# A change to a kernel

A Trainium2 kernel in raw Bass. Each change is traced through the code before it is run; then its result is given, and at the end why.

## The inputs

From the reference program:

~~~python
kernel_name = 'mk_dlrm_tower_d1_rec_r8_4d5736'
~~~

The reference program's inputs, by name, type and shape:

~~~text
dense_ctx: float32 [512, 16]
ids: int32 [512, 32]
tbl_0: float32 [1250, 256]
tbl_1: float32 [1000, 256]
tbl_2: float32 [1000, 256]
tbl_3: float32 [1250, 256]
tbl_4: float32 [1250, 256]
tbl_5: float32 [1000, 256]
tbl_6: float32 [1000, 256]
tbl_7: float32 [12500, 256]
tbl_8: float32 [1000, 256]
tbl_9: float32 [1000, 256]
tbl_10: float32 [1250, 256]
tbl_11: float32 [12500, 256]
tbl_12: float32 [1000, 256]
tbl_13: float32 [1000, 256]
tbl_14: float32 [1250, 256]
tbl_15: float32 [1000, 256]
tbl_16: float32 [1250, 256]
tbl_17: float32 [1250, 256]
tbl_18: float32 [12500, 256]
tbl_19: float32 [1000, 256]
tbl_20: float32 [1000, 256]
tbl_21: float32 [1250, 256]
tbl_22: float32 [1250, 256]
tbl_23: float32 [1000, 256]
tbl_24: float32 [1000, 256]
tbl_25: float32 [1000, 256]
tbl_26: float32 [12500, 256]
tbl_27: float32 [1000, 256]
tbl_28: float32 [12500, 256]
tbl_29: float32 [1250, 256]
tbl_30: float32 [12500, 256]
tbl_31: float32 [1250, 256]
W_top1: float32 [512, 512]
b_top1: float32 [512]
W_top2: float32 [512, 256]
b_top2: float32 [256]
W_top3: float32 [256, 1]
~~~

## The kernel

This version passes the check below.

~~~python
from contextlib import ExitStack
import concourse.bass as bass
from concourse import mybir
P = 128
F = 32
D = 256
B = 512
DENSE = 16
H1, H2 = 512, 256
KD = D // P
FH = 4
HOT_ROWS = 1000
HP, HC = 125, 8
HH = HC // 2
UNIT = 32
FS = P // UNIT
SLOTS = F // FS
PAIRS = SLOTS // 2
TILE = 128
TILES = B // TILE
UNITS = TILE // UNIT
HOT_B = B - TILE
EX = P // F
GROUPS = UNIT // EX
QJ = F // EX
N1, N2 = H1 // P, H2 // P
HI, LO = 0, 1
def dlrm_program(nc, tables, row_ids, row_base, hot_ids, hot_row_number, dense_t, identity,
                 w1, w1_dense, b1, w2, b2, w3, y):
    f32, f32r, i32 = mybir.dt.float32, mybir.dt.float32r, mybir.dt.int32
    ACT = mybir.ActivationFunctionType
    ALU = mybir.AluOpType
    with ExitStack() as ctx:
        def sb(name, shape, dt=f32):
            return ctx.enter_context(nc.sbuf_tensor(name, shape, dt))
        def ps(name, shape):
            return ctx.enter_context(nc.psum_tensor(name, shape, f32))
        def sem(name):
            return ctx.enter_context(nc.semaphore(name))
        ids_sb = sb("ids_sb", [P, TILES * UNITS * SLOTS], i32)
        base_sb = sb("base_sb", [P, TILES * UNITS * SLOTS], i32)
        row_idx = sb("row_idx", [P, TILES * UNITS * SLOTS], i32)
        tile_idx = sb("tile_idx", [P, UNITS * SLOTS], i32)
        hot_ids_sb = sb("hot_ids_sb", [HP, FH, HOT_B], i32)
        hot_row_sb = sb("hot_row_sb", [HP, HC])
        one_hot = sb("one_hot", [HP, 2, HC, HOT_B], f32r)
        hot_table = sb("hot_table", [HP, 2, 2, HC, D], f32r)
        hot_t = sb("hot_t", [P, KD, HOT_B, FH])
        ident = sb("ident", [P, P])
        emb = sb("emb", [P, UNITS * SLOTS, D])
        emb_t = sb("emb_t", [P, 2, 2, KD, UNIT, F], f32r)
        feat = sb("feat", [P, QJ, B])
        dense_sb = sb("dense_sb", [DENSE, B])
        w1_sb = sb("w1_sb", [P, QJ, H1])
        w1_dense_sb = sb("w1_dense_sb", [DENSE, H1])
        w2_sb = sb("w2_sb", [P, N1, H2])
        w3_sb = sb("w3_sb", [P, N2])
        b1_sb = sb("b1_sb", [P, N1])
        b2_sb = sb("b2_sb", [P, N2])
        h1 = sb("h1", [P, N1, TILE])
        h2 = sb("h2", [P, N2, TILE])
        y_sb = sb("y_sb", [1, B])
        def staged(f, half):
            words = HH * D
            place = w1_sb[0:HP, :, :].rearrange("p a b -> p (a b)")
            return place[:, (f % 2 * 2 + half) * words:(f % 2 * 2 + half + 1) * words]
        def hot_part(f, half, part):
            return hot_table[:, f % 2, part, half * HH:(half + 1) * HH, :].rearrange("p k d -> p (k d)")
        tr_ps = [ps(f"tr_ps{i}", [P, KD, UNIT, 2 * FS]) for i in range(2)]
        dots_ps = ps("dots_ps", [P, GROUPS, 2, P])
        top_ps = [ps(f"top_ps{i}", [P, 4, TILE]) for i in range(2)]
        def hot_ps(c):
            return top_ps[c][:, 0:HOT_B // TILE, :].rearrange("p a b -> p (a b)")
        ids_loaded = sem("ids_loaded")
        hot_row_loaded = sem("hot_row_loaded")
        hot_ids_loaded = [sem(f"hot_ids_loaded{f}") for f in range(FH)]
        table_loaded = [[sem(f"table_loaded{f}_{half}") for half in range(2)] for f in range(FH)]
        ident_loaded = sem("ident_loaded")
        biases_loaded = sem("biases_loaded")
        weights_loaded = sem("weights_loaded")
        idx_based = sem("idx_based")
        idx_ready = sem("idx_ready")
        units_begun = sem("units_begun")
        gathered = [[sem(f"gathered{u}_{p}") for p in range(PAIRS)] for u in range(UNITS)]
        one_hot_ready = sem("one_hot_ready")
        hi_split = sem("hi_split")
        lo_split = sem("lo_split")
        hot_done = sem("hot_done")
        hot_copied = sem("hot_copied")
        transposed = sem("transposed")
        pair_hi = sem("pair_hi")
        pair_lo = sem("pair_lo")
        hot_hi = sem("hot_hi")
        hot_lo = sem("hot_lo")
        dots_done = sem("dots_done")
        hi_lo_out = sem("hi_lo_out")
        extracted = sem("extracted")
        l1_done = sem("l1_done")
        h1_ready = sem("h1_ready")
        l2_done = sem("l2_done")
        h2_ready = sem("h2_ready")
        l3_done = sem("l3_done")
        y_ready = sem("y_ready")
        y_stored = sem("y_stored")
        WEIGHT_LOADS = 4 + QJ
        block = ctx.enter_context(nc.Block())
        @block.sync
        def _(sp):
            sp.dma_start(ids_sb[:], row_ids).then_inc(ids_loaded, 16)
            sp.dma_start(base_sb[:], row_base).then_inc(ids_loaded, 16)
            sp.dma_start(hot_row_sb[:], hot_row_number).then_inc(hot_row_loaded, 16)
            for f in range(FH):
                if f < 2:
                    sp.dma_start(hot_ids_sb[:, f, :], hot_ids[f].partition_broadcast(HP)).then_inc(hot_ids_loaded[f], 16)
            for f in range(FH):
                if f >= 2:
                    sp.dma_start(hot_ids_sb[:, f, :], hot_ids[f].partition_broadcast(HP)).then_inc(hot_ids_loaded[f], 16)
                    sp.wait_ge(lo_split, 2 * (f - 1))
                first_row = tables.shape[0] - (FH - f) * HOT_ROWS
                table = tables[first_row:first_row + HOT_ROWS, :].rearrange("(p h k) d -> h p (k d)", h=2, k=HH)
                for half in range(2):
                    if f > 0:
                        sp.wait_ge(transposed, (f - 1) * PAIRS + half + 2)
                    sp.dma_start(staged(f, half), table[half]).then_inc(table_loaded[f][half], 16)
                if f == 0:
                    sp.dma_start(ident[:], identity).then_inc(ident_loaded, 16)
            sp.dma_start(dense_sb[:], dense_t).then_inc(weights_loaded, 16)
            sp.dma_start(w1_dense_sb[:], w1_dense).then_inc(weights_loaded, 16)
            sp.dma_start(w2_sb[:], w2).then_inc(weights_loaded, 16)
            sp.dma_start(w3_sb[:], w3).then_inc(weights_loaded, 16)
            sp.dma_start(b1_sb[:], b1).then_inc(biases_loaded, 16)
            sp.dma_start(b2_sb[:], b2).then_inc(biases_loaded, 16)
            sp.wait_ge(lo_split, 2 * FH)
            for j in range(QJ):
                sp.wait_ge(transposed, (UNITS - 1) * PAIRS + 1 + j // 2)
                sp.dma_start(w1_sb[:, j, :], w1[:, j, :]).then_inc(weights_loaded, 16)
            sp.wait_ge(y_ready, TILES)
            sp.dma_start(y, y_sb[:]).then_inc(y_stored, 16)
            sp.wait_ge(y_stored, 16)
        @block.gpsimd
        def _(pool):
            def gather_tile(t, t_first):
                for u in range(UNITS):
                    pool.wait_ge(idx_ready, t * UNITS + u + 1)
                    if not t_first:
                        pool.wait_ge(transposed, ((t - 1) * UNITS + u + 1) * PAIRS)
                    pool.sem_inc(units_begun, 1)
                    for s in range(SLOTS if t_first else SLOTS - 1):
                        slot = u * SLOTS + s
                        nc.gpsimd.indirect_dma_start(
                            emb[:, slot, :], None, tables,
                            bass.IndirectOffsetOnAxis(tile_idx[:, slot:slot + 1], 0),
                        ).then_inc(gathered[u][s // 2], 16)
            gather_tile(0, True)
            for t in range(1, TILES):
                gather_tile(t, False)
        @block.tensor
        def _(pe):
            def select_hot(f, c):
                if c == 0:
                    pe.wait_ge(one_hot_ready, f + 1)
                if f > 0:
                    pe.wait_ge(hot_copied, (f - 1) * KD + c + 1)
                for half in range(2):
                    if c == 0:
                        pe.wait_ge(lo_split, 2 * f + half + 1)
                    for part in (HI, LO):
                        for k in range(half * HH, (half + 1) * HH):
                            last = nc.tensor.matmul(hot_ps(c), hot_table[:, f % 2, part, k, c * P:(c + 1) * P],
                                                    one_hot[:, f % 2, k, :], start=(part == HI and k == 0),
                                                    stop=(part == LO and k == HC - 1))
                last.then_inc(hot_done, 1)
            def transpose_pair(t, u, p, t_first=False):
                if p < PAIRS - 1:
                    pe.wait_ge(gathered[u][p], 32 * t + 32)
                else:
                    pe.wait_ge(gathered[u][p], 16 * t + 32)
                if not (t_first and u == 0 and p < 2):
                    pe.wait_ge(pair_lo, (t * UNITS + u) * PAIRS + p - 1)
                slots = (2 * p, 2 * p + 1) if p < PAIRS - 1 or t_first else (2 * p,)
                for s in slots:
                    for c in range(KD):
                        last = nc.tensor.transpose(tr_ps[p % 2][:, c, :, (s % 2) * FS:(s % 2 + 1) * FS],
                                                   emb[:, u * SLOTS + s, c * P:(c + 1) * P], ident[:])
                last.then_inc(transposed, 1)
            def products(n, u, hot=True):
                pe.wait_ge(pair_lo, (n + 1) * PAIRS)
                if hot:
                    pe.wait_ge(hot_lo, n - UNITS + 1)
                if not (isinstance(n, int) and n == 0):
                    pe.wait_ge(extracted, n)
                for g in range(GROUPS):
                    for c in range(KD):
                        group = emb_t[:, u % 2, :, c, g * EX:(g + 1) * EX, :].rearrange("p a e f -> p a (e f)")
                        last = nc.tensor.matmul(dots_ps[:, g, :, :], group[:, HI, :], group,
                                                start=(c == 0), stop=(c == KD - 1))
                last.then_inc(dots_done, 1)
            def layer1_dense(t, m, start):
                return nc.tensor.matmul(top_ps[m % 2][:, m // 2, :], w1_dense_sb[:, m * P:(m + 1) * P],
                                        dense_sb[:, t * TILE:(t + 1) * TILE], start=start, stop=not start)
            def layer1(t, m, dense_before=False):
                if m == 0:
                    pe.wait_ge(weights_loaded, WEIGHT_LOADS * 16)
                    pe.wait_ge(extracted, (t + 1) * UNITS)
                if m >= 2:
                    pe.wait_ge(h1_ready, t * N1 + m - 1)
                out = top_ps[m % 2][:, m // 2, :]
                for j in range(QJ):
                    nc.tensor.matmul(out, w1_sb[:, j, m * P:(m + 1) * P], feat[:, j, t * TILE:(t + 1) * TILE],
                                     start=(j == 0), stop=False)
                last = layer1_dense(t, m, False)
                last.then_inc(l1_done, 1)
            def layer2(t):
                pe.wait_ge(h1_ready, (t + 1) * N1)
                for m in range(N2):
                    for k in range(N1):
                        last = nc.tensor.matmul(top_ps[m % 2][:, 2, :], w2_sb[:, k, m * P:(m + 1) * P],
                                                h1[:, k, :], start=(k == 0), stop=(k == N1 - 1))
                    last.then_inc(l2_done, 1)
            def layer3(t):
                pe.wait_ge(h2_ready, (t + 1) * N2)
                for k in range(N2):
                    last = nc.tensor.matmul(top_ps[0][0:1, 3, :], w3_sb[:, k:k + 1], h2[:, k, :],
                                            start=(k == 0), stop=(k == N2 - 1))
                last.then_inc(l3_done, 1)
            def first_tile():
                for u in range(UNITS):
                    transpose_pair(0, u, 0, True)
                    transpose_pair(0, u, 1, True)
                    if u > 0:
                        products(u - 1, u - 1, False)
                    select_hot(u, 0)
                    transpose_pair(0, u, 2, True)
                    transpose_pair(0, u, 3, True)
                    select_hot(u, 1)
            def unit(t, u, hot_before=True):
                transpose_pair(t, u, 0)
                transpose_pair(t, u, 1)
                products(t * UNITS + u - 1, (u - 1) % UNITS, hot_before)
                if u == 1:
                    layer1(t - 1, 0)
                if u == 2:
                    layer1(t - 1, 2)
                if u == 3:
                    layer2(t - 1)
                transpose_pair(t, u, 2)
                transpose_pair(t, u, 3)
                if u == 1:
                    layer1(t - 1, 1)
                if u == 2:
                    layer1(t - 1, 3)
                if u == 3:
                    layer3(t - 1)
            pe.wait_ge(ident_loaded, 16)
            first_tile()
            unit(1, 0, False)
            for u in range(1, UNITS):
                unit(1, u)
            for t in range(2, TILES):
                for u in range(UNITS):
                    unit(t, u)
            products(TILES * UNITS - 1, UNITS - 1)
            for m in range(N1):
                layer1(TILES - 1, m)
            layer2(TILES - 1)
            layer3(TILES - 1)
        def blocks_out(part, t, u, e):
            for q in range(EX):
                src = dots_ps[e * F:(e + 1) * F, :, part, e * F + q * QJ:e * F + (q + 1) * QJ]
                dst = feat[q * F:(q + 1) * F, :, t * TILE + u * UNIT:t * TILE + (u + 1) * UNIT]
                yield dst.rearrange("i j (g e) -> i g j e", e=EX)[:, :, :, e], src
        def pair_copies(part, u, p, t_first):
            n = 2 * FS if p < PAIRS - 1 or t_first else FS
            dst = emb_t[:, u % 2, part, :, :, 2 * p * FS:2 * p * FS + n]
            return dst.rearrange("p c e f -> p (c e) f"), tr_ps[p % 2][:, :, :, 0:n].rearrange("p c e f -> p (c e) f")
        def hot_view(part, u):
            return emb_t[:, u % 2, part, :, :, F - FH:F]
        def hot_unit(t, u):
            return hot_t[:, :, (t - 1) * TILE + u * UNIT:(t - 1) * TILE + (u + 1) * UNIT, :]
        @block.scalar
        def _(act):
            def split_table(f):
                for half in range(2):
                    act.wait_ge(table_loaded[f][half], 16)
                    if f >= 2 and half == 0:
                        act.wait_ge(hot_done, (f - 1) * KD)
                    nc.scalar.copy(hot_part(f, half, HI), staged(f, half)).then_inc(hi_split, 1)
            def copy_hot(f, c):
                act.wait_ge(hot_done, f * KD + c + 1)
                nc.scalar.copy(hot_t[:, c, :, f], hot_ps(c)).then_inc(hot_copied, 1)
            def hi_pair(t, u, p, t_first=False):
                act.wait_ge(transposed, (t * UNITS + u) * PAIRS + p + 1)
                dst, src = pair_copies(HI, u, p, t_first)
                nc.scalar.copy(dst, src).then_inc(pair_hi, 1)
            def hi_hot(t, u):
                nc.scalar.copy(hot_view(HI, u), hot_unit(t, u)).then_inc(hot_hi, 1)
            def extract(n, t, u):
                act.wait_ge(dots_done, n + 1)
                for e in range(EX):
                    for dst, src in blocks_out(LO, t, u, e):
                        last = nc.scalar.copy(dst, src)
                    last.then_inc(hi_lo_out, 1)
            def relu1(t, m):
                act.wait_ge(l1_done, t * N1 + m + 1)
                nc.scalar.activation(h1[:, m, :], top_ps[m % 2][:, m // 2, :], ACT.Relu,
                                     bias=b1_sb[:, m:m + 1]).then_inc(h1_ready, 1)
            def relu2(t):
                for m in range(N2):
                    act.wait_ge(l2_done, t * N2 + m + 1)
                    nc.scalar.activation(h2[:, m, :], top_ps[m % 2][:, 2, :], ACT.Relu,
                                         bias=b2_sb[:, m:m + 1]).then_inc(h2_ready, 1)
            def copy_y(t):
                act.wait_ge(l3_done, t + 1)
                nc.scalar.copy(y_sb[:, t * TILE:(t + 1) * TILE], top_ps[0][0:1, 3, :]).then_inc(y_ready, 1)
            def first_tile():
                for u in range(UNITS):
                    hi_pair(0, u, 0, True)
                    if u == 0:
                        split_table(0)
                    hi_pair(0, u, 1, True)
                    if u > 0:
                        extract(u - 1, 0, u - 1)
                    copy_hot(u, 0)
                    hi_pair(0, u, 2, True)
                    hi_pair(0, u, 3, True)
                    if u < UNITS - 1:
                        split_table(u + 1)
                    copy_hot(u, 1)
            def unit(t, u):
                hi_pair(t, u, 0)
                hi_pair(t, u, 1)
                hi_hot(t, u)
                if u == 0:
                    hi_pair(t, u, 2)
                    hi_pair(t, u, 3)
                extract(t * UNITS + u - 1, t if u > 0 else t - 1, (u - 1) % UNITS)
                if u == 1:
                    relu1(t - 1, 0)
                if u == 2:
                    relu1(t - 1, 2)
                if u == 3:
                    relu2(t - 1)
                if u > 0:
                    hi_pair(t, u, 2)
                    hi_pair(t, u, 3)
                if u == 1:
                    relu1(t - 1, 1)
                if u == 2:
                    relu1(t - 1, 3)
                if u == 3:
                    copy_y(t - 1)
            first_tile()
            act.wait_ge(hot_copied, FH * KD)
            act.wait_ge(biases_loaded, 32)
            for t in range(1, TILES):
                for u in range(UNITS):
                    unit(t, u)
            extract(TILES * UNITS - 1, TILES - 1, UNITS - 1)
            for m in range(N1):
                relu1(TILES - 1, m)
            relu2(TILES - 1)
            copy_y(TILES - 1)
        @block.vector
        def _(dve):
            def refill_indices(t, u):
                nc.vector.tensor_copy(tile_idx[:, u * SLOTS:(u + 1) * SLOTS],
                                      row_idx[:, (t * UNITS + u) * SLOTS:(t * UNITS + u + 1) * SLOTS]).then_inc(idx_ready, 1)
            def build_one_hot(f):
                dve.wait_ge(hot_ids_loaded[f], 16)
                if f >= 2:
                    dve.wait_ge(hot_done, (f - 1) * KD)
                for k in range(HC):
                    last = nc.vector.tensor_scalar(one_hot[:, f % 2, k, :], hot_ids_sb[:, f, :],
                                                   hot_row_sb[:, k:k + 1], None, ALU.is_equal)
                last.then_inc(one_hot_ready, 1)
            def split_table(f):
                for half in range(2):
                    dve.wait_ge(hi_split, 2 * f + half + 1)
                    nc.vector.tensor_tensor(hot_part(f, half, LO), staged(f, half),
                                            hot_part(f, half, HI).bitcast(f32), ALU.subtract).then_inc(lo_split, 1)
            def lo_pair(t, u, p, t_first=False):
                dve.wait_ge(pair_hi, (t * UNITS + u) * PAIRS + p + 1)
                dst, src = pair_copies(LO, u, p, t_first)
                hi, _ = pair_copies(HI, u, p, t_first)
                nc.vector.tensor_tensor(dst, src, hi.bitcast(f32), ALU.subtract).then_inc(pair_lo, 1)
            def lo_hot(t, u):
                dve.wait_ge(hot_hi, (t - 1) * UNITS + u + 1)
                nc.vector.tensor_tensor(hot_view(LO, u), hot_unit(t, u), hot_view(HI, u).bitcast(f32),
                                        ALU.subtract).then_inc(hot_lo, 1)
            def extract(n, t, u):
                for e in range(EX):
                    dve.wait_ge(hi_lo_out, n * EX + e + 1)
                    for dst, src in blocks_out(HI, t, u, e):
                        last = nc.vector.scalar_tensor_tensor(out=dst, in0=src, scalar=0.5, in1=dst,
                                                              op0=ALU.mult, op1=ALU.add)
                last.then_inc(extracted, 1)
            def unit(t, u, more):
                lo_pair(t, u, 0)
                lo_pair(t, u, 1)
                lo_hot(t, u)
                if u > 0:
                    extract(t * UNITS + u - 1, t, u - 1)
                lo_pair(t, u, 2)
                lo_pair(t, u, 3)
                if u == 0:
                    extract(t * UNITS - 1, t - 1, UNITS - 1)
                if more:
                    refill_indices(t + 1, u)
            def first_tile():
                for u in range(UNITS):
                    lo_pair(0, u, 0, True)
                    if u == 0:
                        split_table(0)
                    lo_pair(0, u, 1, True)
                    if u > 0:
                        extract(u - 1, 0, u - 1)
                    lo_pair(0, u, 2, True)
                    lo_pair(0, u, 3, True)
                    refill_indices(1, u)
                    if u < UNITS - 1:
                        split_table(u + 1)
                    if u + 2 < FH:
                        build_one_hot(u + 2)
            dve.wait_ge(ids_loaded, 32)
            nc.vector.tensor_tensor(row_idx[:], ids_sb[:], base_sb[:], ALU.add).then_inc(idx_based, 1)
            dve.wait_ge(idx_based, 1)
            for u in range(UNITS):
                refill_indices(0, u)
            dve.wait_ge(hot_row_loaded, 16)
            build_one_hot(0)
            build_one_hot(1)
            first_tile()
            for t in range(1, TILES - 1):
                for u in range(UNITS):
                    unit(t, u, True)
            for u in range(UNITS):
                unit(TILES - 1, u, False)
            extract(TILES * UNITS - 1, TILES - 1, UNITS - 1)
def kernel(**inputs):
    import numpy as np
    import concourse.bacc as bacc
    from concourse.bass_utils import run_bass_kernel_spmd
    tables = [np.asarray(inputs[f"tbl_{f}"]) for f in range(F)]
    hot = [f for f in range(F) if tables[f].shape[0] == HOT_ROWS][:FH]
    order = [f for f in range(F) if f not in hot] + hot
    ids = np.asarray(inputs["ids"])
    row_ids = ids[:, order].reshape(TILES * UNITS, UNIT, SLOTS, FS).transpose(1, 3, 0, 2).reshape(P, -1)
    starts = np.cumsum([0] + [tables[f].shape[0] for f in order[:-1]]).astype(np.int32)
    row_base = np.broadcast_to(starts.reshape(SLOTS, FS).T[None, :, None, :], (UNIT, FS, TILES * UNITS, SLOTS))
    w_top1 = np.asarray(inputs["W_top1"])
    pairs = F * (F - 1) // 2
    slot = np.argsort(order)
    w1 = np.zeros((EX, F, QJ, H1), w_top1.dtype)
    for a, b in (np.triu_indices(F, k=1), np.triu_indices(F, k=1)[::-1]):
        w1[slot[b] // QJ, slot[a], slot[b] % QJ] = w_top1[:pairs]
    def chunks(w, n):
        return np.asarray(w).reshape(n, P, -1).transpose(1, 0, 2)
    arrays = {
        "tables": np.concatenate([tables[f] for f in order], axis=0),
        "row_ids": row_ids,
        "row_base": row_base.reshape(P, -1),
        "hot_ids": ids[TILE:, hot].T,
        "hot_row_number": np.arange(HOT_ROWS, dtype=np.float32).reshape(HP, HC),
        "dense_t": np.asarray(inputs["dense_ctx"]).T,
        "identity": np.eye(P, dtype=np.float32),
        "w1": w1.reshape(P, QJ, H1),
        "w1_dense": w_top1[pairs:],
        "b1": chunks(inputs["b_top1"], N1)[:, :, 0],
        "w2": chunks(inputs["W_top2"], N1),
        "b2": chunks(inputs["b_top2"], N2)[:, :, 0],
        "w3": chunks(inputs["W_top3"], N2)[:, :, 0],
    }
    arrays = {name: np.ascontiguousarray(a) for name, a in arrays.items()}
    nc = bacc.Bacc("TRN2", target_bir_lowering=False, num_devices=1)
    aps = {name: nc.dram_tensor(name, a.shape, mybir.dt.from_np(a.dtype), kind="ExternalInput").ap()
           for name, a in arrays.items()}
    y = nc.dram_tensor("y", (1, B), mybir.dt.float32, kind="ExternalOutput").ap()
    dlrm_program(nc, y=y, **aps)
    result = run_bass_kernel_spmd(nc, [arrays], core_ids=[0])
    return result.results[0]["y"].reshape(B, 1)
~~~

## The check

Each version is built for the chip and then run in the instruction-level simulator with its race detector on. The run must end, and the outputs must be finite and agree with the reference within bounds. A version can fail by a data race, a semaphore race, a deadlock, NaN or inf, wrong values, a read of memory that it has not written, or a refusal by the build. The simulator fills memory that was never written with NaN and refuses most reads of bytes that still belong to an earlier tile.

## Change 1, to the kernel above

~~~diff
--- before.py
+++ after.py
@@ -40,7 +40,6 @@
         ids_sb = sb("ids_sb", [P, TILES * UNITS * SLOTS], i32)
         base_sb = sb("base_sb", [P, TILES * UNITS * SLOTS], i32)
         row_idx = sb("row_idx", [P, TILES * UNITS * SLOTS], i32)
-        tile_idx = sb("tile_idx", [P, UNITS * SLOTS], i32)
         hot_ids_sb = sb("hot_ids_sb", [HP, FH, HOT_B], i32)
         hot_row_sb = sb("hot_row_sb", [HP, HC])
         one_hot = sb("one_hot", [HP, 2, HC, HOT_B], f32r)
@@ -79,8 +78,6 @@
         biases_loaded = sem("biases_loaded")
         weights_loaded = sem("weights_loaded")
         idx_based = sem("idx_based")
-        idx_ready = sem("idx_ready")
-        units_begun = sem("units_begun")
         gathered = [[sem(f"gathered{u}_{p}") for p in range(PAIRS)] for u in range(UNITS)]
         one_hot_ready = sem("one_hot_ready")
         hi_split = sem("hi_split")
@@ -107,7 +104,6 @@
         @block.sync
         def _(sp):
             sp.dma_start(ids_sb[:], row_ids).then_inc(ids_loaded, 16)
-            sp.dma_start(base_sb[:], row_base).then_inc(ids_loaded, 16)
             sp.dma_start(hot_row_sb[:], hot_row_number).then_inc(hot_row_loaded, 16)
             for f in range(FH):
                 if f < 2:
@@ -139,30 +135,25 @@
             sp.wait_ge(y_stored, 16)
         @block.gpsimd
         def _(pool):
-            def gather_tile(t, t_first):
-                for u in range(UNITS):
-                    pool.wait_ge(idx_ready, t * UNITS + u + 1)
-                    if not t_first:
+            pool.wait_ge(idx_based, 1)
+            for t in range(TILES):
+                for u in range(UNITS):
+                    if t > 0:
                         pool.wait_ge(transposed, ((t - 1) * UNITS + u + 1) * PAIRS)
-                    pool.sem_inc(units_begun, 1)
-                    for s in range(SLOTS if t_first else SLOTS - 1):
-                        slot = u * SLOTS + s
+                    for s in range(SLOTS if t == 0 else SLOTS - 1):
+                        column = (t * UNITS + u) * SLOTS + s
                         nc.gpsimd.indirect_dma_start(
-                            emb[:, slot, :], None, tables,
-                            bass.IndirectOffsetOnAxis(tile_idx[:, slot:slot + 1], 0),
+                            emb[:, u * SLOTS + s, :], None, tables,
+                            bass.IndirectOffsetOnAxis(row_idx[:, column:column + 1], 0),
                         ).then_inc(gathered[u][s // 2], 16)
-            gather_tile(0, True)
-            for t in range(1, TILES):
-                gather_tile(t, False)
         @block.tensor
         def _(pe):
             def select_hot(f, c):
-                if c == 0:
-                    pe.wait_ge(one_hot_ready, f + 1)
                 if f > 0:
                     pe.wait_ge(hot_copied, (f - 1) * KD + c + 1)
                 for half in range(2):
                     if c == 0:
+                        pe.wait_ge(one_hot_ready, 2 * f + half + 1)
                         pe.wait_ge(lo_split, 2 * f + half + 1)
                     for part in (HI, LO):
                         for k in range(half * HH, (half + 1) * HH):
@@ -183,43 +174,46 @@
                         last = nc.tensor.transpose(tr_ps[p % 2][:, c, :, (s % 2) * FS:(s % 2 + 1) * FS],
                                                    emb[:, u * SLOTS + s, c * P:(c + 1) * P], ident[:])
                 last.then_inc(transposed, 1)
-            def products(n, u, hot=True):
+            def products(n):
                 pe.wait_ge(pair_lo, (n + 1) * PAIRS)
-                if hot:
+                if n >= UNITS:
                     pe.wait_ge(hot_lo, n - UNITS + 1)
-                if not (isinstance(n, int) and n == 0):
+                if n > 0:
                     pe.wait_ge(extracted, n)
                 for g in range(GROUPS):
                     for c in range(KD):
-                        group = emb_t[:, u % 2, :, c, g * EX:(g + 1) * EX, :].rearrange("p a e f -> p a (e f)")
+                        group = emb_t[:, n % 2, :, c, g * EX:(g + 1) * EX, :].rearrange("p a e f -> p a (e f)")
                         last = nc.tensor.matmul(dots_ps[:, g, :, :], group[:, HI, :], group,
                                                 start=(c == 0), stop=(c == KD - 1))
                 last.then_inc(dots_done, 1)
-            def layer1_dense(t, m, start):
-                return nc.tensor.matmul(top_ps[m % 2][:, m // 2, :], w1_dense_sb[:, m * P:(m + 1) * P],
-                                        dense_sb[:, t * TILE:(t + 1) * TILE], start=start, stop=not start)
+            def layer1_dense(t, m):
+                if t == 0 and m == 0:
+                    pe.wait_ge(weights_loaded, WEIGHT_LOADS * 16)
+                nc.tensor.matmul(top_ps[m % 2][:, m // 2, :], w1_dense_sb[:, m * P:(m + 1) * P],
+                                 dense_sb[:, t * TILE:(t + 1) * TILE], start=True, stop=False)
             def layer1(t, m, dense_before=False):
-                if m == 0:
-                    pe.wait_ge(weights_loaded, WEIGHT_LOADS * 16)
-                    pe.wait_ge(extracted, (t + 1) * UNITS)
+                out = top_ps[m % 2][:, m // 2, :]
                 if m >= 2:
                     pe.wait_ge(h1_ready, t * N1 + m - 1)
-                out = top_ps[m % 2][:, m // 2, :]
+                if not dense_before:
+                    layer1_dense(t, m)
+                if m == 0:
+                    pe.wait_ge(extracted, (t + 1) * UNITS)
                 for j in range(QJ):
-                    nc.tensor.matmul(out, w1_sb[:, j, m * P:(m + 1) * P], feat[:, j, t * TILE:(t + 1) * TILE],
-                                     start=(j == 0), stop=False)
-                last = layer1_dense(t, m, False)
+                    last = nc.tensor.matmul(out, w1_sb[:, j, m * P:(m + 1) * P], feat[:, j, t * TILE:(t + 1) * TILE],
+                                            start=False, stop=(j == QJ - 1))
                 last.then_inc(l1_done, 1)
             def layer2(t):
-                pe.wait_ge(h1_ready, (t + 1) * N1)
                 for m in range(N2):
                     for k in range(N1):
+                        if m == 0:
+                            pe.wait_ge(h1_ready, t * N1 + k + 1)
                         last = nc.tensor.matmul(top_ps[m % 2][:, 2, :], w2_sb[:, k, m * P:(m + 1) * P],
                                                 h1[:, k, :], start=(k == 0), stop=(k == N1 - 1))
                     last.then_inc(l2_done, 1)
             def layer3(t):
-                pe.wait_ge(h2_ready, (t + 1) * N2)
                 for k in range(N2):
+                    pe.wait_ge(h2_ready, t * N2 + k + 1)
                     last = nc.tensor.matmul(top_ps[0][0:1, 3, :], w3_sb[:, k:k + 1], h2[:, k, :],
                                             start=(k == 0), stop=(k == N2 - 1))
                 last.then_inc(l3_done, 1)
@@ -228,15 +222,16 @@
                     transpose_pair(0, u, 0, True)
                     transpose_pair(0, u, 1, True)
                     if u > 0:
-                        products(u - 1, u - 1, False)
+                        products(u - 1)
                     select_hot(u, 0)
                     transpose_pair(0, u, 2, True)
                     transpose_pair(0, u, 3, True)
-                    select_hot(u, 1)
-            def unit(t, u, hot_before=True):
+                    if u < UNITS - 1:
+                        select_hot(u, 1)
+            def unit(t, u):
                 transpose_pair(t, u, 0)
                 transpose_pair(t, u, 1)
-                products(t * UNITS + u - 1, (u - 1) % UNITS, hot_before)
+                products(t * UNITS + u - 1)
                 if u == 1:
                     layer1(t - 1, 0)
                 if u == 2:
@@ -245,6 +240,8 @@
                     layer2(t - 1)
                 transpose_pair(t, u, 2)
                 transpose_pair(t, u, 3)
+                if t == 1 and u == 0:
+                    select_hot(FH - 1, 1)
                 if u == 1:
                     layer1(t - 1, 1)
                 if u == 2:
@@ -253,15 +250,14 @@
                     layer3(t - 1)
             pe.wait_ge(ident_loaded, 16)
             first_tile()
-            unit(1, 0, False)
-            for u in range(1, UNITS):
-                unit(1, u)
-            for t in range(2, TILES):
+            for t in range(1, TILES):
                 for u in range(UNITS):
                     unit(t, u)
-            products(TILES * UNITS - 1, UNITS - 1)
+            products(TILES * UNITS - 1)
+            for m in range(2):
+                layer1_dense(TILES - 1, m)
             for m in range(N1):
-                layer1(TILES - 1, m)
+                layer1(TILES - 1, m, m < 2)
             layer2(TILES - 1)
             layer3(TILES - 1)
         def blocks_out(part, t, u, e):
@@ -279,6 +275,7 @@
             return hot_t[:, :, (t - 1) * TILE + u * UNIT:(t - 1) * TILE + (u + 1) * UNIT, :]
         @block.scalar
         def _(act):
+            act.dma_start(base_sb[:], row_base).then_inc(ids_loaded, 16)
             def split_table(f):
                 for half in range(2):
                     act.wait_ge(table_loaded[f][half], 16)
@@ -325,15 +322,17 @@
                     hi_pair(0, u, 3, True)
                     if u < UNITS - 1:
                         split_table(u + 1)
-                    copy_hot(u, 1)
+                        copy_hot(u, 1)
             def unit(t, u):
                 hi_pair(t, u, 0)
                 hi_pair(t, u, 1)
-                hi_hot(t, u)
                 if u == 0:
                     hi_pair(t, u, 2)
                     hi_pair(t, u, 3)
                 extract(t * UNITS + u - 1, t if u > 0 else t - 1, (u - 1) % UNITS)
+                if t == 1 and u == 0:
+                    copy_hot(FH - 1, 1)
+                    act.wait_ge(hot_copied, FH * KD)
                 if u == 1:
                     relu1(t - 1, 0)
                 if u == 2:
@@ -343,6 +342,7 @@
                 if u > 0:
                     hi_pair(t, u, 2)
                     hi_pair(t, u, 3)
+                hi_hot(t, u)
                 if u == 1:
                     relu1(t - 1, 1)
                 if u == 2:
@@ -350,7 +350,6 @@
                 if u == 3:
                     copy_y(t - 1)
             first_tile()
-            act.wait_ge(hot_copied, FH * KD)
             act.wait_ge(biases_loaded, 32)
             for t in range(1, TILES):
                 for u in range(UNITS):
@@ -362,14 +361,12 @@
             copy_y(TILES - 1)
         @block.vector
         def _(dve):
-            def refill_indices(t, u):
-                nc.vector.tensor_copy(tile_idx[:, u * SLOTS:(u + 1) * SLOTS],
-                                      row_idx[:, (t * UNITS + u) * SLOTS:(t * UNITS + u + 1) * SLOTS]).then_inc(idx_ready, 1)
-            def build_one_hot(f):
-                dve.wait_ge(hot_ids_loaded[f], 16)
-                if f >= 2:
-                    dve.wait_ge(hot_done, (f - 1) * KD)
-                for k in range(HC):
+            def build_one_hot(f, half):
+                if half == 0:
+                    dve.wait_ge(hot_ids_loaded[f], 16)
+                    if f >= 2:
+                        dve.wait_ge(hot_done, (f - 1) * KD)
+                for k in range(half * HH, (half + 1) * HH):
                     last = nc.vector.tensor_scalar(one_hot[:, f % 2, k, :], hot_ids_sb[:, f, :],
                                                    hot_row_sb[:, k:k + 1], None, ALU.is_equal)
                 last.then_inc(one_hot_ready, 1)
@@ -394,18 +391,16 @@
                         last = nc.vector.scalar_tensor_tensor(out=dst, in0=src, scalar=0.5, in1=dst,
                                                               op0=ALU.mult, op1=ALU.add)
                 last.then_inc(extracted, 1)
-            def unit(t, u, more):
+            def unit(t, u):
                 lo_pair(t, u, 0)
                 lo_pair(t, u, 1)
-                lo_hot(t, u)
                 if u > 0:
                     extract(t * UNITS + u - 1, t, u - 1)
                 lo_pair(t, u, 2)
                 lo_pair(t, u, 3)
                 if u == 0:
                     extract(t * UNITS - 1, t - 1, UNITS - 1)
-                if more:
-                    refill_indices(t + 1, u)
+                lo_hot(t, u)
             def first_tile():
                 for u in range(UNITS):
                     lo_pair(0, u, 0, True)
@@ -414,27 +409,23 @@
                     lo_pair(0, u, 1, True)
                     if u > 0:
                         extract(u - 1, 0, u - 1)
+                    if 2 <= u + 1 < FH:
+                        build_one_hot(u + 1, 0)
                     lo_pair(0, u, 2, True)
                     lo_pair(0, u, 3, True)
-                    refill_indices(1, u)
-                    if u < UNITS - 1:
+                    if u + 1 < FH:
                         split_table(u + 1)
-                    if u + 2 < FH:
-                        build_one_hot(u + 2)
+                    if 2 <= u + 1 < FH:
+                        build_one_hot(u + 1, 1)
             dve.wait_ge(ids_loaded, 32)
             nc.vector.tensor_tensor(row_idx[:], ids_sb[:], base_sb[:], ALU.add).then_inc(idx_based, 1)
-            dve.wait_ge(idx_based, 1)
-            for u in range(UNITS):
-                refill_indices(0, u)
             dve.wait_ge(hot_row_loaded, 16)
-            build_one_hot(0)
-            build_one_hot(1)
+            for f, half in ((0, 0), (0, 1), (1, 0), (1, 1)):
+                build_one_hot(f, half)
             first_tile()
-            for t in range(1, TILES - 1):
-                for u in range(UNITS):
-                    unit(t, u, True)
-            for u in range(UNITS):
-                unit(TILES - 1, u, False)
+            for t in range(1, TILES):
+                for u in range(UNITS):
+                    unit(t, u)
             extract(TILES * UNITS - 1, TILES - 1, UNITS - 1)
 def kernel(**inputs):
     import numpy as np
~~~

### Trace

1. Hunks in order.
- `tile_idx`, `idx_ready`, `units_begun` and `refill_indices` go; the gathers index `row_idx` directly behind `idx_based`.
- The `base_sb` load moves from SP to ACT (`ids_loaded`).
- `one_hot_ready` counts halves, in `select_hot` and `build_one_hot`.
- `products(n)` uses `n % 2` and `n >= UNITS`.
- `layer1_dense` comes first with `start=True`; the `weights_loaded` and `extracted` waits move (`top_ps`).
- `layer2` and `layer3` wait per k on `h1_ready` and `h2_ready`.
- `select_hot(3,1)` and `copy_hot(3,1)` move into unit (1,0), with the `hot_copied` wait.
- The tail issues `layer1_dense(3,0)` and `(3,1)` early.
- `hi_hot` and `lo_hot` move to the end of a unit (`emb_t`).
- The DVE `first_tile` builds one-hots later.

2. Gathers. `row_idx` is written once, after `ids_loaded` reaches 32, the full count of both loads, and increments `idx_based`; Pool waits for 1. The last column is 15*8+6 = 126 < 128. For t>0 the overwrite of `emb` keeps `transposed >= ((t-1)*4+u+1)*4`, which is 4 for (1,0) and 48 for (3,3). The `gathered` counts are unchanged. An ACT DMA is HWDGE with no cast, so it is legal. Closed.

3. One-hot counts. The initial four builds give 1..4. At u=1, `build_one_hot(2,0)` waits for `hot_done >= 2` and gives 5, then `(2,1)` gives 6; at u=2 the wait is 4, giving 7 and 8. PE needs `2f+half+1`, which matches.
Is there a cycle at u=1? `hot_done` 2 is `select_hot(0,1)`, at the end of PE's u=0. `select_hot(2,0)` needs 6, which DVE issues after `lo_pair(0,1,3)` and `split_table(2)`. ACT's `split_table(2)` needs `hot_done` 2 and SP's load, which needs `lo_split` 2 and `transposed` 6 and 7, all inside u=1. The half-1 overwrite of `one_hot[:, 0]` follows the half-0 wait on the same engine. No cycle.

4. The moved `select_hot(3,1)`. In PE unit (1,0) it follows `transpose_pair(1,0,3)` and waits for `hot_copied >= 6`, which `copy_hot(2,1)` gave in u=2. Its `lo_split` 8 and `one_hot_ready` 8 were awaited in `select_hot(3,0)`. ACT runs `hi_pair` 0..3 (`transposed` 17..20) and `extract(3)` (`dots_done` 4; `products(3)` precedes pair 2 on PE), then `copy_hot(3,1)` waits for `hot_done` 8. PE's pairs 2 and 3 need `pair_lo` 17 and 18, which DVE gives before its `extract(3)`. The chain completes, and `hi_hot(1,0)` reads `hot_t` behind `hot_copied >= 8`.

5. `top_ps` after the hot phase. `layer1(0,0)` writes `top_ps[0]` with the dense matmul before the `extracted` wait. The last read is `copy_hot(3,0)`. `products(4)` precedes it on PE and waits for `hot_lo >= 1`, which follows `hot_hi` 1, which follows the `hot_copied >= 8` wait. That also orders `layer1(0,1)` against `copy_hot(3,1)` on `top_ps[1]`. `weights_loaded` is awaited at t=0, m=0, the first call. Its 12 loads need `transposed` up to 16 and `lo_split` 8, both earlier.

6. Later tiles. `layer1(1,0)` sits in unit (2,1) and writes bank `top_ps[0]`, last read by `relu2(0)` and `copy_y(0)` in ACT unit (1,3). PE's `products(8)` waits for `pair_lo >= 36`, so ACT completed `hi_pair(2,0,3)`, issued after `copy_y(0)`; ScalarE's queue is strict FIFO, and several ACT instructions lie between. The slice written, `[:,0,:]`, was read by `relu1(0,0)`, covered by the `h1_ready` waits.

7. `hi_hot` at the end of the unit. It writes columns 28:32 of `emb_t[:, u%2]`, last read by `products(n-2)`. ACT's earlier `extract(n-2)` waited for `dots_done >= n-1`, so that read is done; for (1,0), `extract(2)` ran in `first_tile`. `lo_hot` follows `hot_hi`. For t>0, pair 3 writes columns 24:28 only. `products(n)` waits for `hot_lo >= n-3`: 1 at n=4, 12 at n=15, which is the total.
Does ACT block before `hi_hot`? At u=3 `relu2` waits for `l2_done`, which PE issues before pair 2; `layer2` needs `relu1(t-1,3)` from u=2. `layer1(t-1,3)` needs `h1_ready` up to m=1 only. `copy_y` comes after `hi_hot` and needs `layer3`, which needs only `relu2`. No cycle. Since UNITS is even, `n % 2` equals the old `u % 2`.

8. Accumulation flags. Each group opens with the dense matmul, `start=True`, and eight matmuls accumulate. In the tail, m=0 and m=1 are open together, but in `top_ps[0]` and `top_ps[1]`, each 4*128*4 = 2048 bytes, one bank. The Trainium skill, "PSUM — Partial Sum Buffer", forbids two open `first_mm` groups only within one bank and quadrant. m=2 opens after m=0 has closed and `h1_ready >= 13`.

9. Early dense writes in the tail. `layer1_dense(3,0)` follows `products(15)`, which waits for `pair_lo >= 64`, `hot_lo >= 12` and `extracted >= 15`. ACT unit (3,3) runs `relu2(2)`, `hi_pair` 2 and 3, `hi_hot`, then `copy_y(2)`, which reads `top_ps[0][0:1, 3, :]`. `hot_lo` 12 implies `hi_hot(3,3)` is done, but `copy_y(2)` comes after it. PE never waits on `y_ready`. In the passing code, `layer1(3,0)` first waited for `extracted >= 16`, which needs ACT's `extract(15)`, issued after `copy_y(2)`. Now that wait comes after the two dense matmuls. So PE's write of `top_ps[0][:,0,:]` (partitions 0..127) and ACT's read of partition 0 share bank and quadrant with nothing between them. The bytes are disjoint, and the same skill page states that disjoint columns of one bank and quadrant still collide. In time, `copy_y(2)` is ready once `hi_hot` ends, while PE still has `lo_hot` and 16 matmuls of `products(15)` ahead, so real overlap is unlikely, yet no semaphore orders the pair.

10. `layer2` with per-k waits. For m=0 it writes `top_ps[0][:,2,:]`, and k=0 waits for `h1_ready >= 4t+1` only. `relu1(t,2)` reads `top_ps[0][:,1,:]` and gives 4t+3.
Inside the units: `layer2(0)` is in unit (1,3) after `products(6)`, which waits for `pair_lo >= 28`, hence `hi_pair(1,2,3)`, issued after `relu1(0,2)`. Bank 0 is clear. Bank 1 is written only at m=1, after `h1_ready >= 4`.
In the tail: `layer1(3,3)` waits for `h1_ready >= 14`, `relu1(3,1)`. Then k=0 and k=1 of `layer2(3)` wait for 13 and 14, already met. `relu1(3,2)` is released by `l1_done` 15 and is unordered with these two writes into bank `top_ps[0]`, on all four quadrants. The removed wait, `h1_ready >= 16`, was what kept them apart. Here the timing is tight: ACT starts after m=2 ends while PE needs only nine matmuls for m=3.

11. `layer3` with per-k waits. k=0 waits for `relu2` m=0, the reader of `top_ps[0][:,2,:]`; `relu2` m=1 reads `top_ps[1]`, another bank. Both `layer3` writes to bank 0 therefore come after its only reader. Closed.

12. Weighing. Counts, indices and accumulation groups agree, and no wait cycle appeared, so deadlock and wrong values are not forecast. Two unordered PE-write and ACT-read pairs on bank `top_ps[0]` remain, both in the tail and both missing an order on every schedule: `layer1_dense(3,0)` against `copy_y(2)` comes first, then `layer2(3)` k=0 and k=1 against `relu1(3,2)`. Both touch disjoint bytes, so the outcome depends on the detector judging PSUM by bank; the check names a bank conflict as a data race. The forecast is a failure by a PSUM bank conflict in the last tile.

Verdict before the run: it fails with a data race (chance of passing: 33 in 100).

### Result

The version failed with a data race.

~~~text
PsumBankConflict: PSUM bank conflict (core 0): PE WRITE(top_ps0) and the earlier Activation READ(top_ps0) both use PSUM bank 6, partitions 0-31, and nothing orders them: the earlier instruction is Activation instruction #354 and engine PE is only synchronized with Activation instructions through #353.
Prior Instruction I-1970 : ACT TensorCopy wait:S[l3_done]>=3 out=[dt.float32@y_sb_set+256:[[512, 1], [1, 128]]] in=[dt.float32@top_ps0_set+384:[[512, 1], [1, 128]]]  update:S[y_ready]++1
Current Instruction I-1440 :  PE Matmult out=[dt.float32@top_ps0_set:[[512, 128], [1, 128]]] in=[dt.float32@dense_sb_set+384:[[512, 16], [1, 128]], dt.float32@w1_dense_sb_set:[[512, 16], [1, 128]]] start_tensor_calc=True stop_tensor_calc=False tile_size=(32, 128) tile_position=(0, 0) 
~~~

## Trying a fix

Step 9 found it: I-1440 is `layer1_dense(3,0)`, I-1970 (Activation #354) is `copy_y(2)`, both on bank 6, partitions 0-31, with PE synchronized only through #353. A `y_ready` wait must order them. Step 10's pair, `layer2(3)` against `relu1(3,2)`, needs `h1_ready >= 15`.

~~~diff
--- before.py
+++ after.py
@@ -208,5 +208,5 @@
                     for k in range(N1):
                         if m == 0:
-                            pe.wait_ge(h1_ready, t * N1 + k + 1)
+                            pe.wait_ge(h1_ready, t * N1 + max(k + 1, N1 - 1))
                         last = nc.tensor.matmul(top_ps[m % 2][:, 2, :], w2_sb[:, k, m * P:(m + 1) * P],
                                                 h1[:, k, :], start=(k == 0), stop=(k == N1 - 1))
@@ -255,4 +255,5 @@
                     unit(t, u)
             products(TILES * UNITS - 1)
+            pe.wait_ge(y_ready, TILES - 1)
             for m in range(2):
                 layer1_dense(TILES - 1, m)
~~~

`y_ready >= 3` puts the dense writes after `copy_y(2)`, whose `l3_done` 3 comes earlier on PE, so no cycle forms; the fourth increment needs `layer3(3)`, after the wait. `h1_ready >= 15` puts bank 6 writes after `relu1(3,2)`, while k=3 still waits for 16 before bank `top_ps[1]` is written. Both counts are reachable. The remaining risk is a later tail conflict hidden by the first, which seems small. Chance of passing: 93 in 100.

The patched version passed the check.

The pass confirms both waits together: `y_ready >= 3` orders the dense write behind `copy_y(2)`, and `h1_ready >= 15` puts `layer2(3)` behind `relu1(3,2)`. No run tested either hunk alone, so none shows that the check would have refused the version without the second, and nothing was run on a chip. The patch cures the fault. It gives up only overlap on one bank, except that `layer1_dense(3,1)`, on the other bank, waits too. The order need not come from `y_ready`: the old wait for `extracted >= 16`, placed before the dense matmuls, would give it too.

## Why change 1 failed

The rule comes from the Trainium skill, "PSUM — Partial Sum Buffer": two engines in one bank and quadrant collide even on disjoint columns. Before the change, `layer1` at `m == 0` waited for `extracted >= 16`, behind `extract(15)`, and `layer2` waited for `h1_ready >= 16`.

On a chip, `PSUM_COLLISION` and wrong data follow if the two overlap in time; only timing separates them here, and that overlap is not run.

The trace in hindsight. The forecast was right, and by the real cause, which step 9 named. The result settles step 12's doubt: the detector judges by bank, disjoint bytes or not.

Three phrases are false, none changing a closure or the forecast. Step 3, "all inside u=1": `lo_split` reaches 2 in u=0. Step 11, "its only reader": `relu1` at m=0 and m=2 and `copy_y` also read `top_ps[0]`; for `layer3(t)` the relevant ones precede `relu2` on ACT. Step 12, "the check names a bank conflict as a data race": the check as printed lists a data race and does not mention PSUM banks; only the result shows that a bank conflict is counted as one.

Step 10's pair, `layer2(3)` against `relu1(3,2)`, was never reported by a run.

To carry over. When a matmul is hoisted above a wait, or a wait is split into finer counts, list the other engines' reads and writes anywhere in the PSUM bank and quadrants it writes, and check that PE's remaining waits cover each one that should come before it. Check the tail separately, because the waits that cover those accesses inside the loop may be absent there.
